# A change to a kernel

A Trainium2 kernel in Tile for eight cores. Each change is traced through the code before it is run; then its result is given, and at the end why.

## The inputs

From the reference program:

~~~python
kernel_name = 'mk_seq_postln_d1_jaxref_r2_29f903'
_drawn_inputs = setup_float32
def setup_float32(seed: int=0):
    np.random.seed(seed)
    _w = jnp.asarray
    def _L0_attn_setup():
        import jax, jax.numpy as jnp
        import numpy as np
        B, S, D = (8, 2048, 512)
        H, DK, DV, L = (8, 64, 64, 128)
        key = jax.random.key(0)
        ks = jax.random.split(key, 6)
        x = jax.random.normal(ks[0], (B, S, D), dtype=jnp.float32)
        sd = 1.0 / np.sqrt(D)
        Wq = jax.random.normal(ks[1], (D, H * DK), dtype=jnp.float32) * sd
        Wk = jax.random.normal(ks[2], (D, H * DK), dtype=jnp.float32) * sd
        Wv = jax.random.normal(ks[3], (D, H * DV), dtype=jnp.float32) * sd
        betas = jax.random.normal(ks[4], (1, H, 1, DV), dtype=jnp.float32)
        Wo = jax.random.normal(ks[5], (H * DV, D), dtype=jnp.float32) * (1.0 / np.sqrt(H * DV))
        return {'x': x, 'Wq': Wq, 'Wk': Wk, 'Wv': Wv, 'betas': betas, 'Wo': Wo}
    _L0_attn_in = _L0_attn_setup()
    def _L0_ffn_setup():
        import jax, jax.numpy as jnp
        import numpy as np
        EPS = 1e-05
        def _quantize(W):
            gamma = jnp.mean(jnp.abs(W))
            return jnp.clip(jnp.round(W / (gamma + EPS)), -1.0, 1.0)
        key = jax.random.key(0)
        k_x, k_w1, k_b1, k_w2, k_b2 = jax.random.split(key, 5)
        n_embd = 512
        d_ff = 4 * n_embd
        B, S = (4, 2048)
        bound1 = 1.0 / np.sqrt(n_embd)
        bound2 = 1.0 / np.sqrt(d_ff)
        x = jax.random.normal(k_x, (B, S, n_embd), dtype=jnp.float32)
        W1 = jax.random.uniform(k_w1, (d_ff, n_embd), jnp.float32, -bound1, bound1)
        b1 = jax.random.uniform(k_b1, (d_ff,), jnp.float32, -bound1, bound1)
        W2 = jax.random.uniform(k_w2, (n_embd, d_ff), jnp.float32, -bound2, bound2)
        b2 = jax.random.uniform(k_b2, (n_embd,), jnp.float32, -bound2, bound2)
        return {'x': x, 'W1': W1, 'b1': b1, 'W2': W2, 'b2': b2}
    _L0_ffn_in = _L0_ffn_setup()
    _d = {'L0_attn_x': _L0_attn_in['x'], 'L0_attn_Wq': _L0_attn_in['Wq'], 'L0_attn_Wk': _L0_attn_in['Wk'], 'L0_attn_Wv': _L0_attn_in['Wv'], 'L0_attn_betas': _L0_attn_in['betas'], 'L0_attn_Wo': _L0_attn_in['Wo'], 'L0_ffn_W1': _L0_ffn_in['W1'], 'L0_ffn_b1': _L0_ffn_in['b1'], 'L0_ffn_W2': _L0_ffn_in['W2'], 'L0_ffn_b2': _L0_ffn_in['b2']}
    _x0 = _d['L0_attn_x']
    _d['L0_attn_x'] = jax.random.normal(jax.random.fold_in(jax.random.key(0), 1), (8, 1024, 512), dtype=_x0.dtype)
    del _x0
    return _d
def setup_float32(seed=0):
    import zlib
    import numpy as np
    out = dict(_drawn_inputs(seed))
    spreads = {}
    factors = {'L0_ffn_b1': 43.484, 'L0_ffn_b2': 64.0}
    for name, (base, spread) in spreads.items():
        noise = np.random.default_rng([zlib.crc32(name.encode()), seed]).standard_normal(out[name].shape)
        drawn = base * np.exp(spread * noise) if base else spread * noise
        out[name] = jnp.asarray(drawn.astype(out[name].dtype))
    for name, factor in factors.items():
        out[name] = (out[name] * factor).astype(out[name].dtype)
    return out
def setup_inputs():
    return {k: jnp.asarray(v).astype(jnp.bfloat16) for k, v in setup_float32(0).items()}
~~~

## The kernel

This version passes the check below.

~~~python
from concourse import bass, mybir
from concourse.masks import make_identity
from concourse.libnrt import PhysicalAddress, logical_to_physical_core_id
from concourse.replica_groups import get_dma_mask_from_physical
BF = mybir.dt.bfloat16
F32 = mybir.dt.float32
ALU = mybir.AluOpType
ACT = mybir.ActivationFunctionType
AX = mybir.AxisListType
ENG = mybir.EngineType
GROUPS = [list(range(8))]
MESH = ("core_a", "core_b", "hbm")
EPS = 1e-5
def input_shard_spec():
    return {
        "L0_attn_x": (MESH, None, None),
        "L0_ffn_W1": (MESH, None),
        "L0_ffn_W2": (None, MESH),
    }
def kernel(tc, ins, outs):
    nc = tc.nc
    x, out = ins["L0_attn_x"], outs[0]
    W1, W2 = ins["L0_ffn_W1"], ins["L0_ffn_W2"]
    b1, b2, betas = ins["L0_ffn_b1"], ins["L0_ffn_b2"], ins["L0_attn_betas"]
    NCH, D, NH = 8, 512, 8
    from contextlib import ExitStack
    with ExitStack() as es:
        const = es.enter_context(tc.sbuf_pool(name="const", bufs=1))
        work = es.enter_context(tc.sbuf_pool(name="work", bufs=2))
        stat = es.enter_context(tc.sbuf_pool(name="stat", bufs=4))
        dram = es.enter_context(tc.tile_pool(name="dram", bufs=1, space=bass.MemoryType.DRAM))
        ps = es.enter_context(tc.psum_pool(name="ps", bufs=1))
        def mm_ps():
            return ps.tile([128, 512], F32, name="mm", bufs=7)
        def tr_ps():
            t = ps.tile([128, 8, 128], BF, name="mm", bufs=7)
            return t
        xn = const.tile([128, NCH, D], BF, name="xn")
        xr = x.rearrange("o (c p) d -> p (o c) d", p=128)
        w1s = const.tile([128, 2, 512], BF, name="w1s")
        w2s = const.tile([128, 4, 256], BF, name="w2s")
        wq = const.tile([128, 4, 512], BF, name="wq")
        wk = const.tile([128, 4, 512], BF, name="wk")
        wv = const.tile([128, 4, 512], BF, name="wv")
        wo = const.tile([128, 4, 512], BF, name="wo")
        for i in range(2):
            if i == 0:
                nc.sync.dma_start(out=xn[:, 0, :], in_=xr[:, 0, :])
                nc.scalar.dma_start(out=xn[:, 1, :], in_=xr[:, 1, :])
            else:
                nc.sync.dma_start(out=xn[:, 2:4, :], in_=xr[:, 2:4, :])
            sl = slice(i * 256, i * 256 + 256)
            nc.sync.dma_start(out=wk[:, :, sl], in_=ins["L0_attn_Wk"].rearrange("(k p) n -> p k n", p=128)[:, :, sl])
        for w, nm in ((wq, "Wq"),):
            for i in range(2):
                sl = slice(i * 256, i * 256 + 256)
                nc.sync.dma_start(out=w[:, :, sl], in_=ins["L0_attn_" + nm].rearrange("(k p) n -> p k n", p=128)[:, :, sl])
        g2 = const.tile([2, 256], BF, name="g2")
        nc.scalar.dma_start(out=g2[:].rearrange("q (j d) -> q j d", j=4), in_=betas.rearrange("o (j q) l d -> (o l q) j d", q=2))
        b1n = const.tile([16, 128], BF, name="b1n")
        b2b = const.tile([128, 512], BF, name="b2b")
        nc.sync.dma_start(out=wv[:], in_=ins["L0_attn_Wv"].rearrange("(k p) n -> p k n", p=128))
        nc.sync.dma_start(out=xn[:, 4:8, :], in_=xr[:, 4:8, :])
        nc.sync.dma_start(out=w1s[:], in_=W1.rearrange("(t p) d -> p t d", p=128))
        nc.sync.dma_start(out=w2s[:], in_=W2.rearrange("(t p) f -> p t f", p=128))
        nc.sync.dma_start(out=wo[:], in_=ins["L0_attn_Wo"].rearrange("(k p) n -> p k n", p=128))
        nc.sync.dma_start(out=b1n[:], in_=b1.rearrange("(t p) -> t p", p=128))
        nc.sync.dma_start(out=b2b[:], in_=b2.rearrange("(o d) -> o d", o=1).to_broadcast([128, 512]))
        nc.scalar.preload_act_table_set("natural_log_exp_and_others")
        wz = const.tile([128, 512], BF, name="wz")
        nc.vector.memset(wz[:], 0.0)
        ident = const.tile([128, 128], BF, name="ident")
        make_identity(nc, ident[:])
        ones = const.tile([128, 128], F32, name="ones")
        nc.vector.memset(ones[:], 1.0)
        sel = const.tile([128, 4, 128], BF, name="sel")
        def selectors():
            for q in range(2):
                r = slice(q * 64, q * 64 + 64)
                nc.vector.tensor_copy(out=sel[r], in_=ident[r, q * 64:q * 64 + 4].unsqueeze(2).to_broadcast([64, 4, 128]))
            nc.vector.tensor_copy(out=sel2[:], in_=ident[0:2, 0:2].unsqueeze(2).to_broadcast([2, 2, 64]))
            nc.vector.tensor_copy(out=self2[:], in_=ident[0:2, 0:2].unsqueeze(2).to_broadcast([2, 2, 128]))
        mneg = [const.tile([128, 128], BF, name=f"mneg{i}") for i in range(2)]
        vb = [const.tile([128, 8, 65], BF, name=f"vb{i}") for i in range(3)]
        v2b = [const.tile([128, 8, 65], BF, name=f"v2b{i}") for i in range(3)]
        for t in mneg:
            nc.gpsimd.memset(t[:], 0.0)
        for t in vb + v2b:
            nc.gpsimd.memset(t[:, :, 64:65], 1.0)
        z0l = const.tile([1, 128], BF, name="z0l")
        nc.vector.memset(z0l[:], 1.0)
        z0r = const.tile([1, 4, 65], BF, name="z0r")
        nc.vector.memset(z0r[:], 0.0)
        nc.vector.memset(z0r[:, :, 64:65], 1.0 / 64)
        joinm = {g: const.tile([128, 128], F32, name=f"joinm{g}") for g in (2, 4)}
        gmask = {g: const.tile([128, g], F32, name=f"gmask{g}") for g in (2, 4)}
        epst = const.tile([128, 1], F32, name="epst")
        nc.vector.memset(epst[:], EPS)
        for g, t in gmask.items():
            n = 128 // g
            nc.gpsimd.memset(t[:], 0.0)
            for i in range(g):
                nc.gpsimd.memset(t[i * n:i * n + n, i:i + 1], 1.0)
        def joins():
            for g, t in joinm.items():
                n = 128 // g
                s = stat.tile([128, n], F32, name=f"joins{g}", bufs=1)
                nc.vector.tensor_reduce(out=s[:], in_=ident[:].rearrange("p (b m) -> p m b", b=g), axis=AX.X, op=ALU.add)
                nc.vector.tensor_copy(out=t[:].rearrange("p (b m) -> p b m", b=g), in_=s[:].unsqueeze(1).to_broadcast([128, g, n]))
        gd = const.tile([128, 8, 64], BF, name="gd")
        gm = const.tile([128, 4, 65], F32, name="gm")
        nc.gpsimd.memset(gm[:], 1.0)
        sel2 = const.tile([2, 2, 64], BF, name="sel2")
        self2 = const.tile([2, 2, 128], BF, name="self2")
        gsg = const.tile([2, 2, 256], BF, name="gsg")
        ge = const.tile([2, 256], F32, name="ge")
        gq = const.tile([2, 2, 256], F32, name="gq")
        def gate_a():
            nc.vector.scalar_tensor_tensor(out=ge[:], in0=g2[:], scalar=-1.0, in1=g2[:], op0=ALU.mult, op1=ALU.min)
            nc.scalar.activation(ge[:], ge[:], ACT.Exp)
            nc.scalar.activation(ge[:], ge[:], ACT.Ln, bias=1.0)
        def gate_b():
            for i, sgn in enumerate((-1.0, 1.0)):
                nc.vector.tensor_scalar(out=gq[:, i], in0=g2[:], scalar1=sgn, scalar2=0.0, op0=ALU.mult, op1=ALU.max)
                nc.vector.tensor_tensor(out=gq[:, i], in0=gq[:, i], in1=ge[:], op=ALU.add)
            nc.scalar.activation(gsg[:], gq[:], ACT.Exp, scale=-1.0)
        def gates():
            p = mm_ps()
            for q in range(2):
                nc.tensor.matmul(p[:].rearrange("p (j q d) -> p j q d", q=2, d=64)[:, :, q, :], lhsT=self2[:, q, :], rhs=gsg[:, 1, :], start=q == 0, stop=q == 1, skip_group_check=True)
            nc.scalar.copy(out=gd[:].rearrange("p h d -> p (h d)"), in_=p[:])
            p = mm_ps()
            nc.tensor.matmul(p[:, 0:256], lhsT=sel2[:].rearrange("k a b -> k (a b)"), rhs=gsg[:, 0, :], start=True, stop=True)
            nc.scalar.copy(out=gm[:, :, 0:64], in_=p[:, 0:256].rearrange("p (a b) -> p a b", a=4))
        asum = const.tile([128, 2], F32, name="asum")
        asall = const.tile([128, 8, 2], F32, name="asall")
        wraw = const.tile([128, 2, 8, 128], BF, name="wraw")
        wqt = const.tile([128, 2, 1024], BF, name="wqt")
        wall = [const.tile([128, 8, 1024], BF, name=f"wall{i}") for i in range(2)]
        w1t = wall[0][:].rearrange("p r (c f) -> p r c f", c=4)
        w2t = wall[1][:].rearrange("p r (t d) -> p (r t) d", t=2)
        b1c = const.tile([128, 16], F32, name="b1c")
        def wprep_sum1():
            nc.vector.tensor_reduce(out=asum[:, 0:1], in_=w1s[:], axis=AX.XY, op=ALU.add, apply_absolute_value=True)
        def wprep_sum2():
            nc.vector.tensor_reduce(out=asum[:, 1:2], in_=w2s[:], axis=AX.XY, op=ALU.add, apply_absolute_value=True)
        def wprep_gather():
            with tc.collective(replica_groups=GROUPS, shared_outs=[asall[:]], sems=1) as cc:
                inc = cc.remote_dma_broadcast_einops(asall[:], asum[:], remote_sem=cc.sems[0], repeat="R p f -> S p R f")
                cc.wait_inc(cc.sems[0], inc, acquire=[asall[:]])
        def wprep_xpose(m, g):
            tp = tr_ps()
            for j in range(4):
                k = g * 4 + j
                if m == 0:
                    dc, ft = k // 2, k % 2
                    src = w1s[:, ft, dc * 128:(dc + 1) * 128]
                else:
                    ft, dc = k // 4, k % 4
                    src = w2s[:, dc, ft * 128:(ft + 1) * 128]
                nc.tensor.transpose(tp[:, j, :], src, ident[:])
            (nc.vector.tensor_copy if g else nc.scalar.copy)(out=wraw[:, m, g * 4:g * 4 + 4, :], in_=tp[:, 0:4, :])
        thr = const.tile([128, 2, 2], F32, name="thr")
        s2 = const.tile([128, 2], F32, name="s2")
        def wprep_s2():
            nc.vector.tensor_reduce(out=s2[:], in_=asall[:].rearrange("p r k -> p k r"), axis=AX.X, op=ALU.add)
        def wprep_thr():
            gps = mm_ps()
            nc.tensor.matmul(gps[:, 0:2], lhsT=ones[:], rhs=s2[:], start=True, stop=True)
            nc.vector.tensor_scalar(out=thr[:, 0, :], in0=gps[:, 0:2], scalar1=0.5 / (2048 * 512), scalar2=0.5 * EPS, op0=ALU.mult, op1=ALU.add)
            nc.vector.tensor_scalar(out=thr[:, 1, :], in0=thr[:, 0, :], scalar1=-1.0, scalar2=None, op0=ALU.mult)
            b1p = tr_ps()
            nc.tensor.transpose(b1p[:, 0, 0:16], b1n[:], ident[0:16, 0:16])
            nc.vector.tensor_copy(out=b1c[:], in_=b1p[:, 0, 0:16])
        def wprep_quant(m):
            src = wraw[:, m].rearrange("p a b -> p (a b)")
            nc.vector.tensor_scalar(out=wqt[:, m, :], in0=src, scalar1=thr[:, 0, m:m + 1], scalar2=None, op0=ALU.is_gt)
            tb = work.tile([128, 1024], BF, name="tb", bufs=1)
            nc.vector.tensor_scalar(out=tb[:], in0=src, scalar1=thr[:, 1, m:m + 1], scalar2=None, op0=ALU.is_lt)
            pool_op(nc.gpsimd.tensor_tensor, out=wqt[:, m, :], in0=wqt[:, m, :], in1=tb[:], op=ALU.subtract)
            with tc.collective(replica_groups=GROUPS, shared_outs=[wall[m][:]], sems=1) as cc:
                inc = cc.remote_dma_broadcast_einops(wall[m][:], wqt[:, m, :], remote_sem=cc.sems[0], repeat="R p f -> S p R f")
                cc.wait_inc(cc.sems[0], inc, acquire=[wall[m][:]])
        xT = const.tile([128, 4, 1024], BF, name="xT")
        qT = [const.tile([128, 4, 512], BF, name=f"qT{i}") for i in range(2)]
        kT = [const.tile([128, 4, 512], BF, name=f"kT{i}") for i in range(2)]
        y = xn
        yT = xT
        memp = ps.tile([128, 4, 65], F32, name="memp")
        class LN:
            def __init__(self, pre, dst, on_act):
                self.pre, self.dst, self.on_act = pre, dst, on_act
                st = stat.tile([128, 6], F32, name="bst")
                nc.vector.bn_stats(out=st[:], in_=pre)
                self.mv = stat.tile([128, 2], F32, name="bmv")
                nc.vector.bn_aggr(out=self.mv[:], in_=st[:])
            def rstd(self):
                self.rs = stat.tile([128, 1], F32, name="brs")
                nc.scalar.activation(self.rs[:], self.mv[:, 1:2], ACT.Ln, bias=epst[:])
                nc.scalar.activation(self.rs[:], self.rs[:], ACT.Exp, scale=-0.5)
            def apply(self):
                mv, rs = self.mv, self.rs
                if self.on_act:
                    nm = stat.tile([128, 1], F32, name="bnm")
                    nc.vector.tensor_scalar(out=nm[:], in0=mv[:, 0:1], scalar1=rs[:, 0:1], scalar2=-1.0, op0=ALU.mult, op1=ALU.mult)
                    nc.scalar.activation(self.dst, self.pre, ACT.Identity, bias=nm[:], scale=rs[:])
                else:
                    nc.vector.tensor_scalar(out=self.dst, in0=self.pre, scalar1=mv[:, 0:1], scalar2=rs[:, 0:1], op0=ALU.subtract, op1=ALU.mult)
        def xpose(c):
            evac = nc.vector.tensor_copy if c in (1, 3) else nc.scalar.copy
            tp = tr_ps()
            for k in range(4):
                nc.tensor.transpose(tp[:, k, :], xn[:, c, k * 128:(k + 1) * 128], ident[:])
            evac(out=xT[:, :, c * 128:(c + 1) * 128], in_=tp[:, 0:4, :])
        def project(half, which, pr, part=None):
            n = 512 if part is None else 256
            o = 0 if part is None else part * 256
            hs = slice(half * 512 + o, half * 512 + o + n)
            w, dst = (wk, kT[half]) if which else (wq, qT[half])
            p = mm_ps()
            for k in range(4):
                nc.tensor.matmul(p[:, 0:n], lhsT=w[:, k, pr * 128:(pr + 1) * 128], rhs=xT[:, k, hs], start=k == 0, stop=k == 3)
            if (which, pr, part) == (0, 3, None):
                nc.scalar.copy(out=dst[:, pr, 0:128], in_=p[:, 0:128])
                nc.scalar.copy(out=dst[:, pr, 128:n], in_=p[:, 128:n])
            else:
                nc.scalar.copy(out=dst[:, pr, o:o + n], in_=p[:, 0:n])
        pool_last = [None]
        def pool_op(fn, **kw):
            if pool_last[0] is None:
                pool_last[0] = fn(**kw)
            else:
                with tc.issue_after(pool_last[0].ins):
                    pool_last[0] = fn(**kw)
        def elu_a(k, which):
            src = (kT if which else qT)[k.c // 4][:, :, k.cs]
            e = work.tile([128, 4, 128], BF, name="elu", bufs=4)
            nc.vector.tensor_scalar(out=e[:], in0=src, scalar1=0.0, scalar2=None, op0=ALU.min)
            pos = None
            if k.c > 0:
                pos = work.tile([128, 4, 128], BF, name="pos", bufs=4)
                nc.vector.tensor_scalar(out=pos[:], in0=src, scalar1=0.0, scalar2=None, op0=ALU.max)
            k.elu[which] = src, e, pos
        def elu_b(k, which):
            e = k.elu[which][1]
            nc.scalar.activation(e[:], e[:], ACT.Exp)
        def elu_c(k, which):
            src, e, pos = k.elu[which]
            d = work.tile([128, 4, 128], BF, name="skT" if which else "sqT")
            if pos is None:
                nc.vector.scalar_tensor_tensor(out=d[:], in0=src, scalar=1.0, in1=e[:], op0=ALU.add, op1=ALU.max)
            else:
                pool_op(nc.gpsimd.tensor_tensor, out=d[:], in0=pos[:], in1=e[:], op=ALU.add)
            k.s[which] = d
        mem_prev = [None]
        class Chunk:
            pass
        def at_scores(k):
            c, half, cs = k.c, k.c // 4, k.cs
            k.mn = mneg[c % 2]
            S = [mm_ps() for q in range(2)]
            for pr in range(4):
                for q in range(2):
                    r = slice(q * 64, q * 64 + 64)
                    nc.tensor.matmul(S[q][:, pr * 128:pr * 128 + 128], lhsT=qT[half][r, pr, cs], rhs=kT[half][r, pr, cs], start=True, stop=True)
            for q in range(2):
                nc.vector.tensor_reduce(out=k.mn[:, q * 64:q * 64 + 4], in_=S[q][:].rearrange("p (a b) -> p a b", a=4), axis=AX.X, op=ALU.max, negate=True)
        def at_values(k):
            c = k.c
            p = mm_ps()
            for j in range(4):
                nc.tensor.matmul(p[:], lhsT=xT[:, j, c * 128:c * 128 + 128], rhs=wv[:, j, :], start=j == 0, stop=j == 3)
            k.v, k.v2 = vb[c % 3], v2b[c % 3]
            nc.scalar.copy(out=k.v[:, :, 0:64], in_=p[:].rearrange("p (h d) -> p h d", h=8))
            pool_op(nc.gpsimd.tensor_tensor, out=k.v2[:, :, 0:64], in0=k.v[:, :, 0:64], in1=gd[:], op=ALU.mult)
        def at_maxt(k):
            tp = tr_ps()
            nc.tensor.transpose(tp[:, 0, :], k.mn[:], ident[:])
            k.mT = work.tile([128, 128], BF, name="mT")
            nc.vector.tensor_copy(out=k.mT[:], in_=tp[:, 0, :])
        def at_skt(k):
            if k.c == NCH - 1:
                return
            tp = tr_ps()
            for pr in range(4):
                nc.tensor.transpose(tp[:, pr, :], k.s[1][:, pr, :], ident[:])
            k.sk = work.tile([128, 512], BF, name="sk")
            nc.vector.tensor_copy(out=k.sk[:], in_=tp[:, 0:4, :].rearrange("p a b -> p (a b)"))
        def at_probs(k):
            half, cs = k.c // 4, k.cs
            ST = [mm_ps() for q in range(2)]
            for pr in range(4):
                for q in range(2):
                    r = slice(q * 64, q * 64 + 64)
                    nc.tensor.matmul(ST[q][:, pr * 128:pr * 128 + 128], lhsT=kT[half][r, pr, cs], rhs=qT[half][r, pr, cs], start=pr == 0, stop=False, skip_group_check=True)
            for pr in range(4):
                for q in range(2):
                    r = slice(q * 64, q * 64 + 64)
                    nc.tensor.matmul(ST[q][:, pr * 128:pr * 128 + 128], lhsT=sel[r, pr, :], rhs=k.mT[r, :], start=False, stop=True, skip_group_check=True)
            k.PT = work.tile([128, 2, 512], BF, name="PT")
            for q in range(2):
                nc.scalar.activation(k.PT[:, q, :], ST[q][:], ACT.Exp, scale=0.125)
        def normed(dst, ps2, stname):
            for q in range(2):
                a3 = ps2[q][:, 0:260].rearrange("p (a b) -> p a b", b=65)
                ra = stat.tile([128, 4], F32, name=stname)
                nc.vector.reciprocal(out=ra[:], in_=a3[:, :, 64])
                nc.vector.tensor_tensor(out=dst[:, :, q, :], in0=a3[:, :, 0:64], in1=ra[:].unsqueeze(2).to_broadcast([128, 4, 64]), op=ALU.mult)
        def at_read(k):
            if k.c == 0:
                return
            mem = mem_prev[0]
            k.tA = work.tile([128, 4, 2, 64], BF, name="tA")
            A = [mm_ps() for q in range(2)]
            for pr in range(4):
                for q in range(2):
                    r = slice(q * 64, q * 64 + 64)
                    nc.tensor.matmul(A[q][:, pr * 65:pr * 65 + 65], lhsT=k.s[0][r, pr, :], rhs=mem[r, pr, :], start=True, stop=True)
            normed(k.tA, A, "ra")
        def at_write(k):
            if k.c == NCH - 1:
                return
            if k.c == 0:
                nc.tensor.matmul(memp[:].rearrange("p a b -> p (a b)"), lhsT=z0l[:], rhs=z0r[:].rearrange("p a b -> p (a b)"), start=True, stop=False, skip_group_check=True)
            for pr in range(4):
                for q in range(2):
                    h = 2 * pr + q
                    nc.tensor.matmul(memp[q * 64:q * 64 + 64, pr, :], lhsT=k.sk[:, h * 64:h * 64 + 64], rhs=k.v[:, h, :], start=False, stop=False, skip_group_check=True)
            mem = work.tile([128, 4, 65], BF, name="mem")
            nc.vector.tensor_tensor(out=mem[:], in0=memp[:], in1=gm[:], op=ALU.mult)
            mem_prev[0] = mem
        def at_local(k):
            B = [mm_ps() for q in range(2)]
            tB = work.tile([128, 4, 2, 64], BF, name="tB")
            for q in range(2):
                for pr in range(4):
                    nc.tensor.matmul(B[q][:, pr * 65:pr * 65 + 65], lhsT=k.PT[:, q, pr * 128:pr * 128 + 128], rhs=k.v2[:, 2 * pr + q, :], start=True, stop=True)
            normed(tB, B, "rb")
            k.att = k.tB = tB
        def at_sum(k):
            if k.c > 0:
                k.att = work.tile([128, 4, 2, 64], BF, name="att")
                if k.c < 6:
                    pool_op(nc.gpsimd.tensor_tensor, out=k.att[:], in0=k.tA[:], in1=k.tB[:], op=ALU.add)
                else:
                    nc.vector.tensor_tensor(out=k.att[:], in0=k.tA[:], in1=k.tB[:], op=ALU.add)
        def at_attt(k):
            tp = tr_ps()
            for pr in range(4):
                nc.tensor.transpose(tp[:, pr, :], k.att[:, pr].rearrange("p q d -> p (q d)"), ident[:])
            k.aT = work.tile([128, 4, 128], BF, name="aT")
            nc.scalar.copy(out=k.aT[:], in_=tp[:, 0:4, :])
        def at_out(k):
            p = mm_ps()
            on_pe = k.c in (1, 2)
            if on_pe:
                nc.tensor.matmul(p[:], lhsT=ident[:], rhs=xn[:, k.c, :], start=True, stop=False)
            for pr in range(4):
                nc.tensor.matmul(p[:], lhsT=k.aT[:, pr, :], rhs=wo[:, pr, :], start=not on_pe and pr == 0, stop=pr == 3)
            if not on_pe:
                r = work.tile([128, 512], F32, name="res")
                nc.vector.tensor_tensor(out=r[:], in0=p[:], in1=xn[:, k.c, :], op=ALU.add)
                p = r
            k.ln = LN(p[:], y[:, k.c, :], True)
        def at_rstd(k):
            k.ln.rstd()
        def at_norm(k):
            k.ln.apply()
        def at_yt(k):
            tp = tr_ps()
            for j in range(4):
                nc.tensor.transpose(tp[:, j, :], y[:, k.c, j * 128:(j + 1) * 128], ident[:])
            nc.scalar.copy(out=yT[:, :, k.c * 128:k.c * 128 + 128], in_=tp[:, 0:4, :])
        FG = [(0, 2), (2, 4), (4, 6), (6, 7), (7, 8)]
        hts, hps = {}, {}
        def ffn1(g, ft):
            c0, c1 = FG[g]
            n = (c1 - c0) * 128
            if ft == 0:
                hts[g] = work.tile([128, 16, 256], BF, name="hT")
            hT = hts[g]
            if n == 256:
                p = mm_ps()[:, 0:256]
            else:
                if ft % 4 == 0:
                    hps[g] = mm_ps()
                p = hps[g][:, ft % 4 * 128:ft % 4 * 128 + 128]
            for j in range(4):
                nc.tensor.matmul(p, lhsT=w1t[:, ft // 2, j, (ft % 2) * 128:(ft % 2) * 128 + 128], rhs=yT[:, j, c0 * 128:c1 * 128], start=j == 0, stop=j == 3, skip_group_check=n < 256)
            if n == 256:
                ffn1_act(hT, ft, n, p, ft % 2 == 0 or g < 2)
            elif ft % 4 == 3:
                for i in range(4):
                    ffn1_act(hT, ft - 3 + i, n, hps[g][:, i * 128:i * 128 + 128], ft != 7)
        def ffn1_act(hT, ft, n, p, on_act):
            if on_act:
                nc.scalar.activation(hT[:, ft, 0:n], p, ACT.Relu, bias=b1c[:, ft:ft + 1])
            else:
                nc.vector.tensor_scalar(out=hT[:, ft, 0:n], in0=p, scalar1=b1c[:, ft:ft + 1], scalar2=0.0, op0=ALU.add, op1=ALU.max)
        f2 = {}
        def ffn2_res(c):
            yb = work.tile([128, 512], BF, name="yb")
            pool_op(nc.gpsimd.tensor_tensor, out=yb[:], in0=y[:, c, :], in1=b2b[:], op=ALU.add)
            return yb
        def ffn2(c, part):
            g = [i for i, (a, b) in enumerate(FG) if a <= c < b][0]
            cs = slice((c - FG[g][0]) * 128, (c - FG[g][0]) * 128 + 128)
            hT = hts[g]
            if part == 0:
                f2[c, 1] = ffn2_res(c)
                f2[c] = mm_ps()
            p = f2[c]
            for ft in range(part * 4, part * 4 + 4):
                nc.tensor.matmul(p[:], lhsT=hT[:, ft, cs], rhs=w2t[:, ft, :], start=ft == 0, stop=ft == 15)
            if part < 3:
                return
            r = work.tile([128, 512], F32, name="res")
            nc.vector.tensor_tensor(out=r[:], in0=p[:], in1=f2[c, 1][:], op=ALU.add)
            o = work.tile([128, 512], BF, name="o", bufs=3)
            f2[c, 2] = o
            f2[c, 3] = LN(r[:], o[:], False)
        fl = Chunk()
        fl.s, fl.o = {}, {}
        UNITS = [(0, 64), (64, 32), (96, 32)]
        def ffn2_last(u, part):
            c = NCH - 1
            t0, n = UNITS[u]
            G, W = 128 // n, 4 * n
            t0 += (c - FG[-1][0]) * 128
            hT = hts[len(FG) - 1]
            if part == 0:
                if u == 0:
                    fl.yb = ffn2_res(c)
                fl.p = mm_ps()
                for g in range(G):
                    nc.tensor.matmul(fl.p[g * n:g * n + n, 0:W], lhsT=ident[:, UNITS[u][0]:UNITS[u][0] + n], rhs=fl.yb[:, g * W:g * W + W], start=True, stop=False, skip_group_check=True)
            p = fl.p
            for ft in range(part * 4, part * 4 + 4):
                for g in range(G):
                    nc.tensor.matmul(p[g * n:g * n + n, 0:W], lhsT=hT[:, ft, t0:t0 + n], rhs=w2t[:, ft, g * W:g * W + W], start=False, stop=ft == 15, skip_group_check=True)
            if part < 3:
                return
            st = stat.tile([128, 6], F32, name="bst")
            nc.vector.bn_stats(out=st[:], in_=p[:, 0:W])
            sm = stat.tile([128, 4, 6], F32, name="bsm")
            nc.vector.tensor_tensor(out=sm[:, 0:G, :], in0=st[:].unsqueeze(1).to_broadcast([128, G, 6]), in1=gmask[G][:].unsqueeze(2).to_broadcast([128, G, 6]), op=ALU.mult)
            fl.s[u] = p, sm
        def ffn2_last_join(u):
            G = 128 // UNITS[u][1]
            p, sm = fl.s[u]
            pm = mm_ps()
            for i in range(4):
                r = slice(i * 32, i * 32 + 32)
                nc.tensor.matmul(pm[r, 0:6 * G], lhsT=joinm[G][:, r], rhs=sm[:, 0:G, :].rearrange("p g s -> p (g s)"), start=True, stop=True)
            mv = stat.tile([128, 2], F32, name="bmv")
            nc.vector.bn_aggr(out=mv[:], in_=pm[:, 0:6 * G])
            rs = stat.tile([128, 1], F32, name="brs")
            nc.scalar.activation(rs[:], mv[:, 1:2], ACT.Ln, bias=epst[:])
            nc.scalar.activation(rs[:], rs[:], ACT.Exp, scale=-0.5)
            fl.s[u] = p, mv, rs
        def ffn2_last_norm(u):
            p, mv, rs = fl.s[u]
            n = UNITS[u][1]
            W = 4 * n
            o = work.tile([128, W], BF, name=f"oh{n}")[:]
            if u < 2:
                nm = stat.tile([128, 1], F32, name="bnm")
                nc.vector.tensor_scalar(out=nm[:], in0=mv[:, 0:1], scalar1=rs[:, 0:1], scalar2=-1.0, op0=ALU.mult, op1=ALU.mult)
                nc.scalar.activation(o, p[:, 0:W], ACT.Identity, bias=nm[:], scale=rs[:])
            else:
                nc.vector.tensor_scalar(out=o, in0=p[:, 0:W], scalar1=mv[:, 0:1], scalar2=rs[:, 0:1], op0=ALU.subtract, op1=ALU.mult)
            fl.o[u] = o
            if u == 2:
                send_last()
        def ffn_rstd(c):
            f2[c, 3].rstd()
        def ffn_norm(c):
            f2[c, 3].apply()
            send(c, f2[c, 2])
        recv = dram.tile([6, 7, 128, 512], BF, name="recv")
        recvs = const.tile([128, 7, 512], BF, name="recvs")
        recvh = const.tile([64, 7, 512], BF, name="recvh")
        recvq = dram.tile([2, 7, 32, 512], BF, name="recvq")
        outr = out.rearrange("b (c p) d -> c b p d", p=128)
        occ = [None]
        def send(c, o):
            cc = occ[0]
            for arm in tc.SwitchCoreId([ENG.Pool, ENG.SP], n=128):
                rank = arm.logical % 8
                root = logical_to_physical_core_id(arm.logical - rank, arm.node_id_4, trn_type="TRN2")
                if rank == 0:
                    nc.sync.dma_start(out=outr[c, 0], in_=o[:])
                    dst = recv[c] if c < 6 else recvs[:]
                    cc.wait_entry_barrier(synchronizes=[dst])
                    total = 0
                    for s in range(1, 8):
                        sp = logical_to_physical_core_id(arm.logical + s, arm.node_id_4, trn_type="TRN2")
                        total += bin(get_dma_mask_from_physical(sp, root)).count("1")
                    cc.wait_inc(cc.sems[c], total, acquire=[dst])
                    nc.sync.dma_start(out=outr[c, 1:8] if c < 6 else outr[c, 1:8].rearrange("b p d -> p b d"), in_=dst)
                else:
                    pa = PhysicalAddress.from_phys(root, node_id=arm.node_id_4)
                    cc.remote_dma(recv[c, rank - 1] if c < 6 else recvs[:, rank - 1, :], o[:], remote_sem=cc.sems[c], pid=pa.pnc, routing_id=pa.rid,
                                  dma_engine_mask=get_dma_mask_from_physical(arm.pa.phys, root))
        def send_last():
            cc, c = occ[0], NCH - 1
            for arm in tc.SwitchCoreId([ENG.Pool, ENG.SP, ENG.Activation], n=128):
                rank = arm.logical % 8
                root = logical_to_physical_core_id(arm.logical - rank, arm.node_id_4, trn_type="TRN2")
                if rank == 0:
                    total = 0
                    for s in range(1, 8):
                        sp = logical_to_physical_core_id(arm.logical + s, arm.node_id_4, trn_type="TRN2")
                        total += bin(get_dma_mask_from_physical(sp, root)).count("1")
                    queue = [nc.sync, nc.sync, nc.scalar]
                    rows = [outr[c][:, t0:t0 + n, :] for t0, n in UNITS]
                    for u, (_, n) in enumerate(UNITS):
                        queue[u].dma_start(out=rows[u][0].rearrange("t (g d) -> g t d", g=128 // n), in_=fl.o[u])
                    cc.wait_entry_barrier(synchronizes=[recvh[:], recvq[:]])
                    for u, (_, n) in enumerate(UNITS):
                        dst = recvq[u - 1] if u else recvh[:]
                        cc.wait_inc(cc.sems[c + u], total if u else total * 2, acquire=[dst])
                        queue[u].dma_start(out=rows[u][1:8] if u else rows[u][1:8].rearrange("b t d -> t b d"), in_=dst)
                else:
                    pa = PhysicalAddress.from_phys(root, node_id=arm.node_id_4)
                    for u, (_, n) in enumerate(UNITS):
                        if u:
                            parts = [(recvq[u - 1, rank - 1].rearrange("t (g d) -> g t d", g=4), fl.o[u])]
                        else:
                            parts = [(recvh[:, rank - 1, g * 256:g * 256 + 256], fl.o[u][g * n:g * n + n, :]) for g in range(2)]
                        for d, s in parts:
                            cc.remote_dma(d, s, remote_sem=cc.sems[c + u], pid=pa.pnc, routing_id=pa.rid,
                                          dma_engine_mask=get_dma_mask_from_physical(arm.pa.phys, root))
        ev = []
        chunks = [Chunk() for c in range(NCH)]
        for c, k in enumerate(chunks):
            k.c, k.cs, k.elu, k.s = c, slice((c % 4) * 128, (c % 4) * 128 + 128), {}, {}
        def at(t, fn, *a):
            ev.append((t, len(ev), fn, a))
        for c in range(NCH):
            k = chunks[c]
            if c > 0:
                for w, t in ((1, -3.2), (0, 0.3)):
                    if w == 1 and c == NCH - 1:
                        continue
                    for i, f in enumerate((elu_a, elu_b, elu_c)):
                        at(4 * c + t + (0, 0.5, 0.9)[i], f, k, w)
            for dt, fn in ((0 if c == 0 else -1.05, at_scores), (-0.7 if c == 4 else 0.2, at_values), (1.9, at_skt), (1.15, at_maxt), (3, at_probs), (3.1, at_read), (3.2, at_write),
                           (5.2, at_local), (5.45, at_sum), (8, at_attt), (9.3, at_out), (10 if c < 4 else 9.75, at_rstd), (11.05 if c == 1 else 10.4 if c < 4 else 10.2, at_norm), (12.05 if c == 1 else 12.2, at_yt)):
                at(4 * c + dt, fn, k)
        at(0.03, wprep_gather)
        at(0.25, xpose, 5)
        at(1.1, xpose, 6)
        at(2.5, xpose, 7)
        for i in range(4):
            at(1 if i == 0 else 3.6 + i, wprep_xpose, i // 2, i % 2)
        at(6.5, wprep_s2)
        at(36, joins)
        at(6.85, wprep_thr)
        at(7.6, wprep_quant, 0)
        at(11.5, wprep_quant, 1)
        for i in range(8):
            at(5.3 + 1.2 * i, project, 1, 1 - i // 4, i % 4)
        for g, t in enumerate((17.35, 25.2, 33.2, 41.2, 45.2)):
            c0, c1 = FG[g]
            for ft in range(16):
                at(t, ffn1, g, ft)
                t += 0.125 * (c1 - c0)
            for c in range(c0, c1):
                if c == NCH - 1:
                    for u, (_, n) in enumerate(UNITS):
                        for p in range(4):
                            if p == 3 and u > 0:
                                at(t, ffn2_last_join, u - 1)
                            at(t, ffn2_last, u, p)
                            t += n / 256
                        if u > 0:
                            at(t, ffn2_last_norm, u - 1)
                    at(t, ffn2_last_join, u)
                    at(t, ffn2_last_norm, u)
                    continue
                for p in range(4):
                    at(t, ffn2, c, p)
                    t += 0.5
                late = 0.5 if c >= 5 else 0
                at(t - 0.2 + late, ffn_rstd, c)
                at(t + 0.1 + late, ffn_norm, c)
        ev.sort(key=lambda e: e[:2])
        with tc.manual_schedule(engines={ENG.PE, ENG.Activation, ENG.DVE}):
            warm = mm_ps()
            for i in range(4):
                nc.tensor.matmul(warm[:], lhsT=wz[:, 0:128], rhs=wz[:], start=True, stop=True)
            xpose(0)
            xpose(1)
            nc.tensor.matmul(warm[:], lhsT=wz[:, 0:128], rhs=wz[:], start=True, stop=True)
            project(0, 1, 0, 0)
            project(0, 1, 1, 0)
            xpose(2)
            xpose(3)
            project(0, 1, 2, 0)
            project(0, 1, 3, 0)
            gate_a()
            gate_b()
            selectors()
            for pr in range(4):
                project(0, 1, pr, 1)
            elu_a(chunks[0], 1)
            elu_b(chunks[0], 1)
            project(0, 0, 0)
            elu_c(chunks[0], 1)
            project(0, 0, 1)
            gates()
            wprep_sum1()
            project(0, 0, 2)
            wprep_sum2()
            project(0, 0, 3)
            xpose(4)
            for e in [e for e in ev if e[0] < 16]:
                e[2](*e[3])
            with tc.collective(replica_groups=GROUPS, shared_outs=[recv[:], recvs[:], recvh[:], recvq[:]], sems=10) as cc:
                occ[0] = cc
                for e in [e for e in ev if e[0] >= 16]:
                    e[2](*e[3])
~~~

## The check

Each version is built for the chip and then run in the instruction-level simulator with its race detector on. The run must end, and the outputs must be finite and agree with the reference within bounds. A version can fail by a data race, a semaphore race, a deadlock, NaN or inf, wrong values, a read of memory that it has not written, or a refusal by the build. The simulator fills memory that was never written with NaN and refuses most reads of bytes that still belong to an earlier tile. Tile gives a tile its slot at its first write; tiles of one tag take their slots in the order in which the code first writes them, while other ready work may be reordered; a deadlock over slots is found when the kernel is built.

## Change 1, to the kernel above

~~~diff
--- before.py
+++ after.py
@@ -92,8 +92,8 @@
         z0r = const.tile([1, 4, 65], BF, name="z0r")
         nc.vector.memset(z0r[:], 0.0)
         nc.vector.memset(z0r[:, :, 64:65], 1.0 / 64)
-        joinm = {g: const.tile([128, 128], F32, name=f"joinm{g}") for g in (2, 4)}
-        gmask = {g: const.tile([128, g], F32, name=f"gmask{g}") for g in (2, 4)}
+        joinm = {g: const.tile([128, 128], F32, name=f"joinm{g}") for g in (4,)}
+        gmask = {g: const.tile([128, g], F32, name=f"gmask{g}") for g in (4,)}
         epst = const.tile([128, 1], F32, name="epst")
         nc.vector.memset(epst[:], EPS)
         for g, t in gmask.items():
@@ -421,7 +421,7 @@
             f2[c, 3] = LN(r[:], o[:], False)
         fl = Chunk()
         fl.s, fl.o = {}, {}
-        UNITS = [(0, 64), (64, 32), (96, 32)]
+        UNITS = [(32 * i, 32) for i in range(4)]
         def ffn2_last(u, part):
             c = NCH - 1
             t0, n = UNITS[u]
@@ -463,14 +463,14 @@
             n = UNITS[u][1]
             W = 4 * n
             o = work.tile([128, W], BF, name=f"oh{n}")[:]
-            if u < 2:
+            if u < 3:
                 nm = stat.tile([128, 1], F32, name="bnm")
                 nc.vector.tensor_scalar(out=nm[:], in0=mv[:, 0:1], scalar1=rs[:, 0:1], scalar2=-1.0, op0=ALU.mult, op1=ALU.mult)
                 nc.scalar.activation(o, p[:, 0:W], ACT.Identity, bias=nm[:], scale=rs[:])
             else:
                 nc.vector.tensor_scalar(out=o, in0=p[:, 0:W], scalar1=mv[:, 0:1], scalar2=rs[:, 0:1], op0=ALU.subtract, op1=ALU.mult)
             fl.o[u] = o
-            if u == 2:
+            if u == 3:
                 send_last()
         def ffn_rstd(c):
             f2[c, 3].rstd()
@@ -479,8 +479,7 @@
             send(c, f2[c, 2])
         recv = dram.tile([6, 7, 128, 512], BF, name="recv")
         recvs = const.tile([128, 7, 512], BF, name="recvs")
-        recvh = const.tile([64, 7, 512], BF, name="recvh")
-        recvq = dram.tile([2, 7, 32, 512], BF, name="recvq")
+        recvq = dram.tile([4, 7, 32, 512], BF, name="recvq")
         outr = out.rearrange("b (c p) d -> c b p d", p=128)
         occ = [None]
         def send(c, o):
@@ -512,25 +511,24 @@
                     for s in range(1, 8):
                         sp = logical_to_physical_core_id(arm.logical + s, arm.node_id_4, trn_type="TRN2")
                         total += bin(get_dma_mask_from_physical(sp, root)).count("1")
-                    queue = [nc.sync, nc.sync, nc.scalar]
                     rows = [outr[c][:, t0:t0 + n, :] for t0, n in UNITS]
-                    for u, (_, n) in enumerate(UNITS):
-                        queue[u].dma_start(out=rows[u][0].rearrange("t (g d) -> g t d", g=128 // n), in_=fl.o[u])
-                    cc.wait_entry_barrier(synchronizes=[recvh[:], recvq[:]])
-                    for u, (_, n) in enumerate(UNITS):
-                        dst = recvq[u - 1] if u else recvh[:]
-                        cc.wait_inc(cc.sems[c + u], total if u else total * 2, acquire=[dst])
-                        queue[u].dma_start(out=rows[u][1:8] if u else rows[u][1:8].rearrange("b t d -> t b d"), in_=dst)
+                    def own(u):
+                        nc.gpsimd.dma_start(out=rows[u][0].rearrange("t (g d) -> g t d", g=4), in_=fl.o[u])
+                    own(0)
+                    own(1)
+                    cc.wait_entry_barrier(synchronizes=[recvq[:]])
+                    for u in range(4):
+                        if u == 1:
+                            own(2)
+                        elif u == 2:
+                            own(3)
+                        cc.wait_inc(cc.sems[c + u], total, acquire=[recvq[u]])
+                        (nc.scalar if u % 2 else nc.sync).dma_start(out=rows[u][1:8], in_=recvq[u])
                 else:
                     pa = PhysicalAddress.from_phys(root, node_id=arm.node_id_4)
-                    for u, (_, n) in enumerate(UNITS):
-                        if u:
-                            parts = [(recvq[u - 1, rank - 1].rearrange("t (g d) -> g t d", g=4), fl.o[u])]
-                        else:
-                            parts = [(recvh[:, rank - 1, g * 256:g * 256 + 256], fl.o[u][g * n:g * n + n, :]) for g in range(2)]
-                        for d, s in parts:
-                            cc.remote_dma(d, s, remote_sem=cc.sems[c + u], pid=pa.pnc, routing_id=pa.rid,
-                                          dma_engine_mask=get_dma_mask_from_physical(arm.pa.phys, root))
+                    for u in range(4):
+                        cc.remote_dma(recvq[u, rank - 1].rearrange("t (g d) -> g t d", g=4), fl.o[u], remote_sem=cc.sems[c + u], pid=pa.pnc, routing_id=pa.rid,
+                                      dma_engine_mask=get_dma_mask_from_physical(arm.pa.phys, root))
         ev = []
         chunks = [Chunk() for c in range(NCH)]
         for c, k in enumerate(chunks):
@@ -617,7 +615,7 @@
             xpose(4)
             for e in [e for e in ev if e[0] < 16]:
                 e[2](*e[3])
-            with tc.collective(replica_groups=GROUPS, shared_outs=[recv[:], recvs[:], recvh[:], recvq[:]], sems=10) as cc:
+            with tc.collective(replica_groups=GROUPS, shared_outs=[recv[:], recvs[:], recvq[:]], sems=11) as cc:
                 occ[0] = cc
                 for e in [e for e in ev if e[0] >= 16]:
                     e[2](*e[3])
~~~

### Trace

1. Hunks in order.
 - `joinm` and `gmask` keep only key 4; `joins()` and the gmask loop iterate over these dicts.
 - `UNITS` goes from (0,64),(64,32),(96,32) to four units (0,32),(32,32),(64,32),(96,32). This changes G, W, the `mm` PSUM tiles, the stat tiles, and the tag `oh{n}` in `work`.
 - `ffn2_last_norm`: ScalarE path for u < 3, VectorE for u == 3, and `send_last()` after u == 3.
 - `recvh` is dropped; `recvq` becomes [4, 7, 32, 512] in DRAM.
 - `send_last`, rank 0: own rows leave through `nc.gpsimd.dma_start`, two before the entry barrier and two between waits; the waits are on `cc.sems[7..10]`, and the forwarding copies alternate between sync and scalar.
 - `send_last`, other ranks: one `remote_dma` per unit.
 - Collective: `shared_outs` loses `recvh`, and `sems` becomes 11.

2. Constants. Every unit has n=32, so G = 128 // 32 = 4 and W = 128. Is any key 2 still requested? `gmask[G]` and `joinm[G]` are read only with G=4. gmask[4] is written by the memset loop: i=0 covers partitions 0..31, i=3 covers 96..127. joinm[4] is written by `joins` at 36, before the join at about 46. Both are covered.

3. Matmuls of `ffn2_last`. The output `p[g*n:g*n+n, 0:W]` covers 32 partitions at 0, 32, 64, 96 and columns 0..127, which is one quadrant per g. `lhsT=ident[:, 32u:32u+32]` gives M=32, and `fl.yb[:, g*128:...]` ends at 512 for g=3. For the FFN part, `t0` = UNITS[u][0] + (7-7)*128, so `hT[:, ft, 0:32]` up to `[:, ft, 96:128]`, within the 128 columns that group 4 writes. Each g has its own start matmul on its own quadrant. The Trainium skill's page on PSUM says `first_mm` clears the bank over the written quadrants only, so the four groups do not clear each other. This is the form that the 32-row units already used.

4. PSUM slots. Tag `mm` has 7 buffers. At the end each unit holds `p` until its norm, and `pm` until its `bn_aggr`. The loop places join(u-1) before part 3 of u and norm(u-1) after it, so roughly two `p` tiles and one `pm` are live. Seven slots cover this.

5. Semaphores. Chunks 0..6 use `cc.sems[0..6]` through `send`; the last chunk uses `cc.sems[7 + u]`, i.e. 7, 8, 9, 10. With `sems=11` index 10 exists. One `remote_dma` per sender and unit means an expected count of `total` for each, where previously unit 0 counted `total * 2` for two pieces. The counts match: no semaphore is shared between units.

6. Shapes of the transfer. `recvq[u, rank - 1]` is [32, 512]; rearranged "t (g d) -> g t d" with g=4 it is [4, 32, 128], against `fl.o[u]` of [128, 128]: 16384 elements on both sides, partition g*32+t holding row t, columns g*128 onward. The own row `rows[u][0]` is [32, 512] and is split alike. `rows[u][1:8]` is [7, 32, 512], equal to `recvq[u]`. All agree. The own copies issue from GpSimd, bf16 to bf16 between SBUF and DRAM, and Pool is in the `SwitchCoreId` list. Legal.

7. Output tiles. The line `o = work.tile([128, W], BF, name=f"oh{n}")[:]` is untouched. It passes no `bufs`, so it takes the pool's: `work = es.enter_context(tc.sbuf_pool(name="work", bufs=2))`. Before the change n=64 named `oh64` (one tile) and n=32 named `oh32` (two tiles): two slots sufficed. Now all four units name `oh32`. Four tiles share two slots.

8. Run by hand. Norm(0): first write of o0, slot A. Norm(1): first write of o1, slot B. Norm(2): `nc.scalar.activation(o, ...)` is the first write of o2, and it needs a slot, so it needs o0 or o1 released. Who are the accessors of o0? Its write in norm(0), and the reads in `send_last`: `own(0)` on rank 0 and `cc.remote_dma(..., fl.o[u], ...)` with u=0 on the others. `fl.o[u] = o` keeps the tile alive until then, and the release depends on all accessors.

9. Can those reads come before norm(2)? `send_last()` is called only under `if u == 3`, after o3 has been written, so in program order the reads of o0 come after the first writes of o2 and o3. Could another order rescue it? PE, Activation and DVE run under `tc.manual_schedule`, so on Activation the write of o2 stays ahead of the Activation part of the `SwitchCoreId` block. That block spans Pool, SP and Activation, and it also reads o2 and o3: on non-root ranks the loop `for u in range(4)` sends all four tiles, and on rank 0 `own(2)` and `own(3)` are in the same arm. A conditional block is scheduled as one unit, so its read of o0 cannot be placed without its reads of o2 and o3.

10. The cycle follows: the write of o2 waits for a slot; slot A waits for the release of o0; that release waits for the `send_last` block; the block needs o2 and o3 written. Slot B with o1 and o3 forms the same cycle. It depends on no timing and appears on every rank's arm.

11. Remaining places. Stat tags `bst`, `bsm`, `bmv`, `brs`, `bnm` have 4 buffers and are consumed unit by unit within the same sequence; nothing after `send_last` is needed to free them. SBUF shrinks: `recvh` at 7*512*2 = 7168 bytes per partition is gone, as is `oh64` at 2*512 bytes. The barrier now synchronises `recvq` alone, matching the only remaining target of the last chunk's remote writes.

12. Weighing. The arithmetic, the quadrants, the semaphore counts and the DRAM views all close. The one fault is certain on every schedule and is met while slots are assigned: four live `oh32` tiles in two slots, with every release behind a block that needs all four. The forecast is a deadlock over slots, found when the kernel is built.

Verdict before the run: it deadlocks (chance of passing: 4 in 100).

### Result

The version deadlocked.

~~~text
concourse.bass_interp.DeadlockException: Deadlock detected!
Tile oh32_3774 (needed by I-3777, InstActivation from kernel.py::469) is waiting for a slot of tag 'oh32' (without tag= or offset=, a tile's tag is its name) of pool 'work' (bufs=2); all of that tag's slots are held by oh32_3600, oh32_3687.
If the tiles on a line above must be live at the same time, raise bufs= for their tag or give some of them another tag.
Core 0, ins I-3786, InstActivation from kernel.py::458 deadlocked waiting for instruction I-3777, InstActivation from kernel.py::469 to start in instruction I-3786
Core 0, ins I-3787, InstActivation from kernel.py::459 deadlocked waiting for instruction I-3786, InstActivation from kernel.py::458 to complete in instruction I-3787
Core 0, ins I-3789, InstTensorScalarPtr from kernel.py::471 deadlocked waiting for instruction I-3787, InstActivation from kernel.py::459 to complete in instruction I-3789
Core 0, ins I-3789, InstTensorScalarPtr from kernel.py::471 deadlocked waiting for instruction I-3777, InstActivation from kernel.py::469 to start in instruction I-3789
Core 0, ins I-3790, BassTileSwitchBlock from kernel.py::506 deadlocked waiting for instruction I-3789, InstTensorScalarPtr from kernel.py::471 to complete in instruction I-3790
Core 0, ins I-3790, BassTileSwitchBlock from kernel.py::506 deadlocked waiting for instruction I-3777, InstActivation from kernel.py::469 to complete in instruction I-3790
Core 0, ins I-3790, BassTileSwitchBlock from kernel.py::506 deadlocked waiting for instruction I-3787, InstActivation from kernel.py::459 to start in instruction I-3790
Core 0, ins I-4448, BassTilePoolBoundary (release boundary of pool ps) from kernel.py::27 deadlocked waiting for instruction I-3777, InstActivation from kernel.py::469 to complete in instruction I-4448
[cut]
~~~

## Trying a fix

Steps 7 to 10 found this: `oh32_3774`, written by I-3777, waits for a `work` slot (bufs=2) while `oh32_3600` and `oh32_3687` hold both until `send_last`, whose switch block I-3790 waits for I-3777. A repair must supply four slots at the tile's allocation.

~~~diff
--- before.py
+++ after.py
@@ -463,5 +463,5 @@
             n = UNITS[u][1]
             W = 4 * n
-            o = work.tile([128, W], BF, name=f"oh{n}")[:]
+            o = work.tile([128, W], BF, name=f"oh{n}", bufs=4)[:]
             if u < 3:
                 nm = stat.tile([128, 1], F32, name="bnm")
~~~

Each of the four `oh32` tiles gets its own slot, so no norm waits for `send_last`. The tag takes 4 * 256 = 1024 bytes per partition, against 1536 for `oh64` and `oh32` before the change, and `recvh` is gone. The remaining risk is a fault that the build error hid, in the Pool copies placed around the entry barrier or in the eleventh semaphore. The counts and views agree, so a pass is likely. Chance of passing: 90 in 100.

The patched version passed the check.

The patched version passed, so the slots, the eleventh semaphore and the Pool copies around the entry barrier hold in the simulator; it was not run on a chip. The patch cures the fault for the check: all four tiles can be live when `send_last()` reads them. Raising `bufs` at the allocation was not the only possible repair, as the fix section's "must" has it: the message also names giving some of the tiles another tag. It adds no order and gives up no part of the change. The change's hunks were run together only, so none is proven alone.

## Why change 1 failed

The rule is the one printed with the check, and the message confirms it: a tile takes its slot at its first write, so tiles of one tag that must all be live at one consumer need that many slots. Before the change `oh{n}` gave one `oh64` and two `oh32`, and the pool's two slots per tag held them all until `send_last()`.

On a chip. The build stops while the instructions are being ordered, so no program exists and nothing reaches a chip.

The trace in hindsight. The forecast was right, and steps 7 to 10 decided it.

Step 2 misplaces the join: the last group's `ffn1` events start at 45.2 and advance the time by 2, so the first `ffn2_last_join` stands at about 48.1, not 46. It still comes after `joins` at 36, so the conclusion of that step holds.

Step 10 adds "Slot B with o1 and o3 forms the same cycle." The code bears this out, though the message prints a wait for a slot only for the third tile. The shortage for o3 was not reached; `bufs=4` removes it as well.

No second fault showed in the patched run.

To carry over. When a change splits work into more units whose tiles share a computed name, count the tiles that get the same name and are still unread when the single consumer runs, and compare that with the `bufs` of the pool or the call.
